# A change to a kernel

A Trainium2 kernel in raw Bass. Each change is traced through the code before it is run; then its result is given, and at the end why.

## The inputs

The reference program's inputs, by name, type and shape:

~~~text
L0_attn_x: float32 [2, 1024, 128]
L0_attn_wq: float32 [16, 64, 128]
L0_attn_wk: float32 [16, 64, 128]
L0_attn_wv: float32 [16, 64, 128]
L0_attn_wo: float32 [128, 1024]
L0_ffn_Wqkv: float32 [6, 128, 3072]
L0_ffn_q_scale: float32 [6, 64]
L0_ffn_k_scale: float32 [6, 64]
L0_ffn_Wo: float32 [6, 1024, 128]
L0_ffn_ln_g: float32 [6, 128]
L0_ffn_ln_b: float32 [6, 128]
L0_ffn_W1: float32 [6, 128, 682]
L0_ffn_b1: float32 [6, 682]
L0_ffn_W2: float32 [6, 341, 128]
L0_ffn_b2: float32 [6, 128]
L1_attn_norm_w: float32 [128]
L1_attn_Wq: float32 [128, 1024]
L1_attn_Wkv: float32 [128, 2048]
L1_attn_Wo: float32 [1024, 128]
L1_attn_q_gamma: float32 [16, 64]
L1_attn_k_gamma: float32 [16, 64]
L1_ffn_router_w: float32 [16, 128]
L1_ffn_bias: float32 [16]
L1_ffn_gate_w: float32 [16, 128, 128]
L1_ffn_up_w: float32 [16, 128, 128]
L1_ffn_down_w: float32 [16, 128, 128]
L1_ffn_sh_gate_w: float32 [128, 256]
L1_ffn_sh_up_w: float32 [128, 256]
L1_ffn_sh_down_w: float32 [256, 128]
~~~

## The kernel

This version passes the check below. Parts that the changes do not touch are left out, as marked.

~~~python
from contextlib import ExitStack
import numpy as np
import concourse.bass as bass
from concourse import mybir
from concourse.alu_op_type import AluOpType as ALU
F32 = mybir.dt.float32
F32R = mybir.dt.float32r
BF16 = mybir.dt.bfloat16
ACT = mybir.ActivationFunctionType
AX = mybir.AxisListType
P = 128
B, S, D = 2, 1024, 128
N = B * S
NT = N // P
H, DH = 16, 64
# ... lines 16 to 21 left out
CH = 512
# ... lines 23 to 32 left out
START = 4
def spread(ap, axis, n):
    a = ap.unsqueeze(axis)
    shape = list(a.shape)
    shape[axis] = n
    return a.broadcast_to(shape)
class Chain:
    def __init__(self, engine, sem, start=0):
        self.engine, self.sem, self.start, self.count = engine, sem, start, 0
    def link(self, instruction):
        instruction.then_inc(self.sem, 1)
        self.count += 1
        self.engine.wait_ge(self.sem, self.start + self.count)
# ... lines 46 to 54 left out
    def sb(name, shape, dt=F32):
        return ctx.enter_context(nc.sbuf_tensor(prefix + name, shape, dt))
# ... lines 57 to 68 left out
def load_and_norm(nc, m, d):
    with ExitStack() as ctx:
        sb, ps, sem = tensors(ctx, nc, "n0_")
# ... lines 72 to 84 left out
        def _(sp):
# ... lines 86 to 90 left out
            sp.dma_start(m.rot_base[:, :, :, :], d["rot_base"]).then_inc(const_in, 16)
# ... lines 92 to 95 left out
        def _(pool):
# ... lines 97 to 103 left out
            for b in range(B):
                nc.gpsimd.tensor_tensor(m.rot[:, b * 8:b * 8 + 8, :, :], m.rot_base[:, :, :, :],
                                        spread(m.rot_scale[:, :, :], 1, 8), ALU.mult).then_inc(zeros, 1)
# ... lines 107 to 110 left out
        def _(dve):
# ... lines 112 to 116 left out
            for t in range(NT):
                nc.vector.tensor_scalar(xn[:, t, :], m.x[:, t, :], mv[:, t, 0:1], rstd[:, t:t + 1],
                                        ALU.subtract, ALU.mult).then_inc(xn_ready, 1)
# ... lines 120 to 138 left out
def causal_attention(nc, m, d):
    TB = S // P
    STEPS = [(b, qi, e) for b in range(B) for qi in range(TB) for e in range(2)]
    NS = len(STEPS)
    PER_CHUNK = 8
# ... lines 144 to 149 left out
    with ExitStack() as ctx:
        sb, ps, sem = tensors(ctx, nc, "a0_")
# ... lines 152 to 166 left out
        names = ("w_in wo_in proj_ps q_ready k_ready v_ready s_ps max_done exp_done dchain norm_done t_ps "
                 "ev_act ev_dve pv_ps ot_ready wo_ps acc_done").split()
        (w_in, wo_in, proj_ps, q_ready, k_ready, v_ready, s_ps, max_done, exp_done, dchain, norm_done, t_ps,
# ... lines 170 to 175 left out
        def _(sp):
            with sp.Fori(0, PAIRS) as g:
                sp.wait_ge(proj_ps, START + g * 12)
                sp.dma_start(w[:, :, :], d["a_wqkv"][bass.ds(g, 1)].rearrange("g d x f -> (g d) x f")).then_inc(w_in, 16)
                sp.wait_ge(wo_ps, START + g * CHUNKS)
                sp.dma_start(wo[:, :], d["a_wo"][bass.ds(g, 1)].rearrange("g f d -> (g f) d")).then_inc(wo_in, 16)
        @block.tensor
        def _(pe):
# ... lines 184 to 207 left out
            def values(g, c):
                b, qc = c // 2, c % 2
                done = first_group[PER_CHUNK * (c + 1)]
                pe.wait_ge(ev_act, START + g * (NG // 2) + (done + 1) // 2)
                pe.wait_ge(ev_dve, START + g * (NG // 2) + done // 2)
# ... lines 213 to 220 left out
            def project(g, c):
                pe.wait_ge(ot_ready, START + g * CHUNKS + c + 1)
                pe.wait_ge(acc_done, START + g * CHUNKS + c)
                if c == 0:
                    pe.wait_ge(wo_in, START + (g + 1) * 16)
                nc.tensor.matmul(psW[:, :], wo[:, :], OT[:, :], start=True, stop=True).then_inc(wo_ps, 1)
            with pe.Fori(0, PAIRS) as g:
                pe.wait_ge(w_in, START + (g + 1) * 16)
                pe.wait_ge(exp_done, START + g * NS)
                for i in range(NCH):
                    for x in range(3):
# ... lines 232 to 243 left out
                        last.then_inc(proj_ps, 1)
# ... lines 245 to 259 left out
        def copy_out(engine, g, r, copy, done):
# ... lines 261 to 263 left out
            engine.wait_ge(t_ps, START + g * NG + r + 1)
            if c >= 2:
                engine.wait_ge(pv_ps, START + g * CHUNKS + c - 1)
            copy(probT[:, c % 2, e, k0:k0 + n, (qi % 4) * P:(qi % 4 + 1) * P],
                 psT[:, r % 2, 0:n * P].rearrange("p (k q) -> p k q", q=P)).then_inc(done, 1)
        @block.scalar
        def _(act):
            def copy(out, in_):
# ... lines 272 to 276 left out
            with act.Fori(0, PAIRS) as g:
                for i in range(NCH):
                    act.wait_ge(proj_ps, START + g * 12 + 3 * i + 1)
                    nc.scalar.activation(QT[:, i * CH:(i + 1) * CH], bank(3 * i), ACT.Copy, scale=DH ** -0.5)\
                        .then_inc(q_ready, 1)
                    act.wait_ge(proj_ps, START + g * 12 + 3 * i + 3)
                    nc.scalar.activation(V[:, 4 * i:4 * i + 4, :], bank(3 * i + 2).rearrange("p (t f) -> p t f", f=P),
                                         ACT.Copy).then_inc(v_ready, 1)
                for s in range(NS + 3):
                    if s % PER_CHUNK == 6 and s > PER_CHUNK:
                        heads_out(g, s // PER_CHUNK - 1)
                    if s >= 3:
                        for r in range(first_group[s - 3], first_group[s - 2]):
                            if r % 2 == 0:
                                copy_out(act, g, r, copy, ev_act)
# ... lines 292 to 300 left out
        def _(dve):
# ... lines 302 to 307 left out
            with dve.Fori(0, PAIRS) as g:
                for i in range(NCH):
                    dve.wait_ge(proj_ps, START + g * 12 + 3 * i + 2)
                    nc.vector.tensor_copy(KT[:, i * CH:(i + 1) * CH], bank(3 * i + 1)).then_inc(k_ready, 1)
                for s in range(NS + 3):
# ... lines 313 to 323 left out
                    if 1 <= s <= NS:
# ... lines 325 to 329 left out
                        nc.vector.tensor_scalar(prob[:, q, 0:keys], prob[:, q, 0:keys], rinv[:, q:q + 1], None,
                                                ALU.mult).then_inc(norm_done, 1)
                add_out(g, CHUNKS - 1)
def windowed_layers(nc, m, d):
    with ExitStack() as ctx:
        sb, ps, sem = tensors(ctx, nc, "b_")
        k = Memory()
        k.w_qkv = sb("w_qkv", [P, 3 * H * DH])
# ... lines 338 to 342 left out
        k.v = sb("v", [P, 2, 2, PAIRS * DH])
# ... lines 344 to 364 left out
class WindowAttention:
    NAMES = ("xs_ready v_ps k_ps q_ps sq_done rot_done ss_done khat_done v_ready win_even win_odd tr_ps tr_act s_ps "
# ... lines 367 to 369 left out
    def __init__(self, ctx, nc, k):
        sb, ps, sem = tensors(ctx, nc, "ba_")
        self.sems = [sem(name) for name in self.NAMES]
        (self.xs_ready, self.v_ps, self.k_ps, self.q_ps, self.sq_done, self.rot_done, self.ss_done, self.khat_done,
# ... lines 374 to 377 left out
    def emit(self, nc, m, d, k, layer):
        with ExitStack() as ctx:
            sb, ps, _ = tensors(ctx, nc, "bt_")
            W = H * DH
# ... lines 382 to 386 left out
            rn = sb("rn", [P, 2, H])
            hat = sb("hat", [P, 2, 2, W])
            QT = sb("QT", [P, PAIRS, P])
            win = sb("win", [P, 2, P // WIN, PAIRS * DH])
# ... lines 391 to 396 left out
            o = sb("o", [P, PAIRS, 2, DH])
# ... lines 398 to 415 left out
            def normed(engine, u, x):
                engine.tensor_tensor(hat[:, u, 1 - x, :].rearrange("p (hp e f) -> p e hp f", e=2, f=DH),
                                     t1[:, x, :].rearrange("p (e hp f) -> p e hp f", e=2, f=DH),
                                     spread(rn[:, x, :].rearrange("p (e hp) -> p e hp", e=2), 3, DH),
                                     ALU.mult).then_inc(s.khat_done, 1)
            block = ctx.enter_context(nc.Block())
            @block.sync
            def _(sp):
# ... lines 424 to 426 left out
                sp.dma_start(m.rot_scale[:, :, :], d["rot_scale"][bass.ds(layer + 1, 1)].rearrange("l a f -> (l a f)")
                             .partition_broadcast(P).rearrange("p (a f) -> p a f", f=DH)).then_inc(k.ffn_in, 16)
# ... lines 429 to 444 left out
            def _(pe):
                def project(n, u, what, first="v"):
                    ps_, third, done = {"v": (psA, 2, s.v_ps), "k": (psB, 1, s.k_ps), "q": (psA, 0, s.q_ps)}[what]
                    if what == first:
# ... lines 449 to 457 left out
                    last.then_inc(done, 1)
# ... lines 459 to 471 left out
                def hat_turn(dst, u, x, g):
                    transpose4(dst, lambda j: hat[:, u, x, (4 * g + j) * P:(4 * g + j + 1) * P])
                def scores(n, u):
                    pe.wait_ge(s.tr_act, START + layer * NACT + (4 if isinstance(n, int) and n == 0 else 2 + 8 * n))
# ... lines 476 to 490 left out
                def band_of(n):
                    b = m.band[:, bass.ds(n, 1), :] if not isinstance(n, int) else m.band[:, n:n + 1, :]
                    return b.broadcast_to([P, PAIRS, 2 * WIN])
                def values(n, u):
# ... lines 495 to 497 left out
                    for hp in range(PAIRS):
                        for e in range(2):
                            for w in range(P // WIN):
                                c = e * BANK + hp * DH
                                last = nc.tensor.matmul(
                                    psD[WIN * w:WIN * (w + 1), c:c + DH],
                                    probT[64 * e:64 * e + 64, hp, WIN * w:WIN * (w + 1)],
                                    win[64 * e:64 * e + 64, u, w, hp * DH:(hp + 1) * DH],
# ... lines 506 to 537 left out
                for n in range(2):
                    for what in "kvq":
                        project(n, n, what, first="k")
# ... lines 541 to 553 left out
            def _(act):
# ... lines 555 to 560 left out
                def square(n, what):
                    x = {"k": 0, "q": 1}[what]
                    act.wait_ge(s.k_ps if x == 0 else s.q_ps, START + base + n + 1)
                    if not isinstance(n, int):
                        act.wait_ge(s.ss_done, START + 2 * (base + n) + x - 1)
                    elif n == 1:
                        act.wait_ge(s.ss_done, START + 2 * base + x + 1)
# ... lines 568 to 615 left out
            def _(dve):
                def shift(n, u):
# ... lines 618 to 620 left out
                    nc.vector.tensor_scalar(xs[64:P, u, 0:1], m.xa[64:P, bass.ds(at, 1)],
                                            m.keep[64:P, bass.ds(n, 1)], None, ALU.mult).then_inc(s.xs_ready, 1)
                def rotate(n, u, what):
                    x = {"k": 0, "q": 1}[what]
                    src = (psB if x == 0 else psA)[:, :].rearrange("p (h c f) -> p h c f", c=2, f=DH // 2)
                    dve.wait_ge(s.sq_done, START + 2 * (base + n) + x + 1)
                    dve.wait_ge(s.khat_done, START + 2 * base + (2 * (n - 1) + x + 1 if not isinstance(n, int) or n >= 1
# ... lines 628 to 630 left out
                    cos = spread(table[:, a, :], 1, H)
                    sin = spread(table[:, a + 1, :].rearrange("p (c f) -> p c f", c=2), 1, H)
                    nc.vector.tensor_tensor(t1[:, x, :].rearrange("p (h f) -> p h f", f=DH),
                                            src.rearrange("p h c f -> p h (c f)"), cos, ALU.mult)
                    nc.vector.tensor_tensor(t2[:, x, :].rearrange("p (h c f) -> p h c f", c=2, f=DH // 2),
                                            src[:, :, ::-1, :], sin, ALU.mult).then_inc(s.rot_done, 1)
                def norms(n, what, link):
                    x = {"k": 0, "q": 1}[what]
                    link(n, nc.vector.tensor_reduce(ss[:, x, :], sq[:, x, :].rearrange("p (h f) -> p h f", f=DH), AX.X, ALU.add))
                    nc.vector.tensor_scalar(ss[:, x, :], ss[:, x, :], 1e-24, None, ALU.max).then_inc(s.ss_done, 1)
                def halo(n, u):
                    dve.wait_ge(s.tr_act, START + layer * NACT + 4 + 8 * n - 12)
                    dve.wait_ge(s.s_ps, START + base + n - 1)
                    nc.vector.tensor_scalar(k.KT[:, u, :, 0:WIN], k.KT[:, 1 - u, :, P:P + WIN],
                                            m.keep[:, bass.ds(n, 1)], None, ALU.mult).then_inc(s.halo_done, 1)
                def subtract_maximum(n, link):
# ... lines 647 to 650 left out
                    nc.vector.tensor_tensor(sc[:, :].rearrange("p (h j) -> p h j", j=2 * WIN), scores,
                                            spread(mx[:, :], 2, 2 * WIN), ALU.subtract).then_inc(s.sub_done, 1)
                def iteration(n, u, projecting, last):
# ... lines 654 to 669 left out
                    nc.vector.tensor_tensor(o[:, :, :, :].rearrange("p h e f -> p e h f"),
                                            psD[:, :].rearrange("p (e h f) -> p e h f", e=2, f=DH),
                                            spread(rr[:, :].rearrange("p (e h) -> p e h", e=2), 3, DH),
                                            ALU.mult).then_inc(s.norm_done, 1)
# ... lines 674 to 684 left out
                done = [0]
                def link0(n, ins):
                    ins.then_inc(s.dchain, 1)
                    done[0] += 1
                    dve.wait_ge(s.dchain, START + layer * (CPT * NT + 2) + done[0])
# ... lines 690 to 695 left out
                for x in range(2):
                    dve.wait_ge(s.pchain, START + 2 * (2 * base + x) + 2)
                    normed(nc.vector, 0, x)
# ... lines 699 to 703 left out
                nc.vector.tensor_scalar(k.KT[:, 1, :, 0:WIN], k.KT[:, 0, :, P:P + WIN], m.keep[:, 1:2], None,
                                        ALU.mult).then_inc(s.halo_done, 1)
# ... lines 706 to 712 left out
            def _(pool):
                def finish(n, u, what):
                    x = {"k": 0, "q": 1}[what]
                    count = 2 * (base + n) + x
                    pool.wait_ge(s.ss_done, START + count + 1)
                    nc.gpsimd.tensor_tensor(rn[:, x, :], ss[:, x, :], m.minus_half[:, 0:H], ALU.pow).then_inc(s.pchain, 1)
# ... lines 719 to 721 left out
                    if not isinstance(n, int):
                        pool.wait_ge(s.tr_ps, START + layer * NTURN + 4 + 9 * (n - 2))
                    normed(nc.gpsimd, u, x)
                for x in range(2):
                    pool.wait_ge(s.ss_done, START + 2 * base + x + 1)
                    nc.gpsimd.tensor_tensor(rn[:, x, :], ss[:, x, :], m.minus_half[:, 0:H], ALU.pow)\
# ... lines 728 to 734 left out
class GatedFfn:
    NAMES = "xs_ready f_ps stat_done rstd_done xn_ready b_ps xnT_ready ga_ps gelu_done h_done y_ps y_done rot_done dchain".split()
    def __init__(self, ctx, nc, k):
        sb, ps, sem = tensors(ctx, nc, "bf_")
# ... lines 739 to 741 left out
    def emit(self, nc, m, d, k, layer):
        with ExitStack() as ctx:
# ... lines 744 to 836 left out
            def _(dve):
                def shift(c):
                    first = c * CH + 1
# ... lines 840 to 842 left out
                    nc.vector.tensor_copy(xs[64:P, c % 2, skip:CH], m.xb[64:P, first - 1 + skip:first + CH - 1])
                    nc.vector.tensor_copy(xs[0:64, c % 2, :], m.xb[0:64, first:first + CH]).then_inc(s.xs_ready, 1)
# ... lines 845 to 856 left out
                def normalise(c):
# ... lines 858 to 860 left out
                    for t in range(T):
                        last = nc.vector.tensor_scalar(xn[:, t, :], psF[:, t * P:(t + 1) * P], mv[:, t, 0:1],
                                                       rstd[:, t:t + 1], ALU.subtract, ALU.mult)
                    last.then_inc(s.xn_ready, 1)
                def gated(c, i):
# ... lines 866 to 870 left out
                    nc.vector.scalar_tensor_tensor(out=h[0:width, c % 2, i, :], in0=psG[0:width, n % 2, 0, :],
                                                   scalar=k.cols[0:width, 3 + i:4 + i], in1=gel[0:width, n % 2, :],
                                                   op0=ALU.add, op1=ALU.mult).then_inc(s.h_done, 1)
# ... lines 874 to 900 left out
            def _(pool):
# ... lines 902 to 906 left out
                for b in range(B):
                    nc.gpsimd.tensor_tensor(m.rot[:, b * 8:b * 8 + 8, :, :], m.rot_base[:, :, :, :],
                                            spread(m.rot_scale[:, :, :], 1, 8), ALU.mult).then_inc(s.rot_done, 1)
def second_norm(nc, m, d):
    with ExitStack() as ctx:
        sb, ps, sem = tensors(ctx, nc, "n1_")
# ... lines 913 to 986 left out
        @block.gpsimd
        def _(pool):
            for i, out in enumerate((rstd, rrms)):
                pool.wait_ge(stat_done, i + 1)
                nc.gpsimd.tensor_tensor(out[:, :], eps_sum[:, :], m.minus_half[:, 0:NT], ALU.pow).then_inc(pow_done, 1)
        @block.vector
        def _(dve):
            chain = Chain(dve, dchain)
            v = nc.vector
            chain.link(v.tensor_tensor(m.branchT[:, :], m.branchT[:, :], m.xa[:, 1:1 + N], ALU.add))
            for c in range(NCH):
                dve.wait_ge(x_ps, T4 * (c + 1))
                tiles = slice(T4 * c, T4 * (c + 1))
                last = v.tensor_tensor(m.x[:, tiles, :], m.x[:, tiles, :],
                                       psX[:, c, :].rearrange("p (t f) -> p t f", f=D), ALU.add)
            chain.link(last)
            norm_statistics(nc, dve, chain.link, m.x, stats, mv, NT)
            v.tensor_scalar(eps_sum[:, :], mv[:, :, 1], LN_EPS, None, ALU.add).then_inc(stat_done, 1)
            dve.wait_ge(pow_done, 1)
            for t in range(NT):
                last = v.tensor_scalar(xn[:, t, :], m.x[:, t, :], mv[:, t, 0:1], rstd[:, t:t + 1],
                                       ALU.subtract, ALU.mult)
            last.then_inc(xn_ready, 1)
            dve.wait_ge(xn_ready, 1)
            chain.link(v.tensor_tensor(xr[:, :, :], xn[:, :, :], xn[:, :, :], ALU.mult))
            chain.link(v.tensor_reduce(ms[:, :], xr[:, :, :], AX.X, ALU.add))
            v.tensor_scalar(eps_sum[:, :], ms[:, :], 1.0 / D, RMS_EPS, ALU.mult, ALU.add).then_inc(stat_done, 1)
            dve.wait_ge(pow_done, 2)
            v.tensor_tensor(xr[:, :, :], xn[:, :, :], spread(rrms[:, :], 2, D), ALU.mult).then_inc(xn_ready, 1)
            def ranks(x, n):
                big = [P, NT, n, n]
                a = above[:, 0:NT * n * n].rearrange("p (t i j) -> p t i j", i=n, j=n)
                q = equal[:, 0:NT * n * n].rearrange("p (t i j) -> p t i j", i=n, j=n)
                mine, other = spread(x, 3, n), spread(x, 2, n)
                v.tensor_tensor(a, other, mine, ALU.is_gt)
                chain.link(v.tensor_tensor(q, other, mine, ALU.is_equal))
                chain.link(v.tensor_tensor(q, q, spread(lower[:, 0:n, 0:n], 1, NT), ALU.mult))
                chain.link(v.tensor_tensor(a, a, q, ALU.add))
                chain.link(v.tensor_reduce(rank[:, 0:NT * n].rearrange("p (t i) -> p t i", i=n), a, AX.X, ALU.add))
            dve.wait_ge(in_, 64)
            dve.wait_ge(score_done, 1)
            chain.link(v.tensor_tensor(s[:, :, :], score[:, :, :], spread(bias[:, :], 1, NT), ALU.add))
            by_pair = s[:, :, :].rearrange("p t (g c a) -> p (t g) c a", g=GROUPS, a=2)
            v.tensor_tensor(pair_max[:, :, :], by_pair[:, :, :, 0], by_pair[:, :, :, 1], ALU.max)
            chain.link(v.tensor_tensor(pair_min[:, :, :], by_pair[:, :, :, 0], by_pair[:, :, :, 1], ALU.min))
            v.tensor_tensor(top[:, :], pair_max[:, :, 0], pair_max[:, :, 1], ALU.max)
            v.tensor_tensor(second[:, :], pair_max[:, :, 0], pair_max[:, :, 1], ALU.min)
            chain.link(v.tensor_tensor(pair_min[:, :, 0], pair_min[:, :, 0], pair_min[:, :, 1], ALU.max))
            chain.link(v.tensor_tensor(second[:, :], second[:, :], pair_min[:, :, 0], ALU.max))
            chain.link(v.tensor_tensor(gscore[:, :, :].rearrange("p t g -> p (t g)"), top[:, :], second[:, :], ALU.add))
            ranks(gscore[:, :, :], GROUPS)
            rank_g = rank[:, 0:NT * GROUPS].rearrange("p (t i) -> p t i", i=GROUPS)
            chain.link(v.tensor_scalar(gsel[:, :, :], rank_g, float(TOP_GROUPS), None, ALU.is_lt))
            chain.link(v.tensor_scalar(gout[:, :, :], gsel[:, :, :], -1.0, None, ALU.add))
            by_group = masked[:, :, :].rearrange("p t (g c) -> p (t g) c", g=GROUPS)
            flat = gsel[:, :, :].rearrange("p t g -> p (t g)"), gout[:, :, :].rearrange("p t g -> p (t g)")
            chain.link(v.tensor_tensor(by_group, s[:, :, :].rearrange("p t (g c) -> p (t g) c", g=GROUPS),
                                       spread(flat[0], 2, E // GROUPS), ALU.mult))
            chain.link(v.tensor_tensor(by_group, by_group, spread(flat[1], 2, E // GROUPS), ALU.add))
            ranks(masked[:, :, :], E)
            chain.link(v.tensor_scalar(masked[:, :, :], rank[:, :].rearrange("p (t i) -> p t i", i=E), float(TOP_K),
                                       None, ALU.is_lt))
            chain.link(v.tensor_tensor(masked[:, :, :], masked[:, :, :], score[:, :, :], ALU.mult))
            chain.link(v.tensor_reduce(wsum[:, :], masked[:, :, :], AX.X, ALU.add))
            chain.link(v.tensor_scalar(wsum[:, :], wsum[:, :], 1e-20, None, ALU.add))
            chain.link(v.reciprocal(wsum[:, :], wsum[:, :]))
            chain.link(v.tensor_scalar(wsum[:, :], wsum[:, :], ROUTE_SCALE, None, ALU.mult))
            v.tensor_tensor(m.combine[:, 0:E, :].rearrange("p e t -> p t e"), masked[:, :, :],
                            spread(wsum[:, :], 2, E), ALU.mult)
            v.memset(m.combine[:, E:NE, :], 1.0)
def capped_attention(nc, m, d):
    TB = S // P
    NS = B * TB * 2
    NJ = NS // 2
    with ExitStack() as ctx:
        sb, ps, sem = tensors(ctx, nc, "c_")
        gamma = sb("gamma", [P, PAIRS + 1, 4])
        factor = sb("factor", [P, PAIRS + 1, 4])
        fac = sb("fac", [P, 4])
        w = sb("w", [P, 3 * P])
# ... lines 1067 to 1073 stand in the diff
        K_hi = sb("K_hi", [P, 2, N], F32R)
        K_lo = sb("K_lo", [P, 2, N], F32R)
        th = sb("th", [P, 4, S])
# ... lines 1077 to 1091 stand in the diff
        block = ctx.enter_context(nc.Block())
        def prepared(g, b):
            return 2 * g + 1 + b, (1 - b) * TB
        EARLY = {2: [0, 1], 3: [4, 5]}
        LATE = {2: [2, 3], 3: [6, 7]}
        TURNS = [(0, 0), (0, 1), (1, 0), (1, 1)]
        SHIFT = 2
        @block.sync
        def _(sp):
            sp.dma_start(gamma[:, :, :], d["c_gamma"].rearrange("a p x -> p a x")).then_inc(g_in, 16)
            sp.dma_start(w[:, :], d["c_wqkv"][0].rearrange("d x f -> d (x f)")).then_inc(w_in, 16)
            with sp.Fori(0, PAIRS) as g:
                sp.wait_ge(wo_ps, START + g * 2 * B)
                sp.dma_start(wo[:, :], d["c_wo"][bass.ds(g, 1)].rearrange("g f d -> (g f) d")).then_inc(wo_in, 16)
                sp.wait_ge(proj_ps, START + (g + 1) * NT)
                sp.dma_start(w[:, :], d["c_wqkv"][bass.ds(g + 1, 1)].rearrange("g d x f -> (g d) (x f)"))\
                    .then_inc(w_in, 16)
            sp.wait_ge(g_in, START + 16)
            sp.wait_ge(w_in, START + (PAIRS + 1) * 16)
            sp.wait_ge(wo_in, START + PAIRS * 16)
        @block.tensor
        def _(pe):
            def scores(g, s):
                b, kt, e = s % NS // (2 * TB), s // 2 % TB, s % 2
                if s % (2 * TB) == 0:
                    half = 2 * g + s // (2 * TB)
                    pe.wait_ge(lo_done, START + 8 * half + 6)
                pe.wait_ge(tanh_done, START + g * NS + s - 1)
                keys = slice(b * S + kt * P, b * S + (kt + 1) * P)
                for K in (K_hi, K_lo):
                    for c in range(2):
                        last = nc.tensor.matmul(psS[:, e, c * BANK:(c + 1) * BANK], K[:, e, keys],
                                                Q[:, e, b * S + c * BANK:b * S + (c + 1) * BANK],
                                                start=K is K_hi, stop=K is K_lo)
                last.then_inc(st_ps, 1)
            def values(g, j):
                b, kt = j // TB % B, j % TB
                pe.wait_ge(exp_done, START + g * NS + 2 * j + 2)
                if kt == 0:
                    pe.wait_ge(ot_ready, START + g * 2 * B + 2 * (j // TB))
                for c in range(2):
                    for e in range(2):
                        last = nc.tensor.matmul(psO[64 * e:64 * e + 64, c * BANK:(c + 1) * BANK],
                                                raw[:, b * TB + kt, 2 * P + 64 * e:2 * P + 64 * e + 64],
                                                prob[:, (2 * j + e) % 4, c * BANK:(c + 1) * BANK],
                                                start=kt == 0, stop=kt == TB - 1)
                last.then_inc(pv_ps, 1)
            def sums(g, b):
                half, _ = prepared(g, b)
                pe.wait_ge(lo_done, START + 8 * half + 8)
                pe.wait_ge(acc_done, START + g * NS + (b + 1) * 2 * TB)
                for c, out in enumerate((psL, psW)):
                    for e in range(2):
                        last = nc.tensor.matmul(out[64 * e:64 * e + 64, :], m.ones[:, 0:64],
                                                acc[b][:, e, c * BANK:(c + 1) * BANK], start=True, stop=True)
                    last.then_inc(sum_ps, 1)
            def project_out(g, b):
                if b == 0:
                    pe.wait_ge(wo_in, START + (g + 1) * 16)
                for c, out in enumerate((psL, psW)):
                    pe.wait_ge(ot_ready, START + g * 2 * B + 2 * b + c + 1)
                    for t in range(4):
                        last = nc.tensor.matmul(out[:, t * P:(t + 1) * P], OT[:, (4 * c + t) * P:(4 * c + t + 1) * P],
                                                wo[:, :], start=True, stop=True)
                    last.then_inc(wo_ps, 1)
            def project_in(g, b, t):
                half, first = prepared(g, b)
                if t == 0:
                    pe.wait_ge(lo_done, START + 8 * half)
                    pe.wait_ge(add_done, START + 2 * (half - 1))
                    if b == 1:
                        pe.wait_ge(w_in, START + (g + 2) * 16)
                if t >= 2:
                    pe.wait_ge(raw_ready, START + TB * half + t - 1)
                nc.tensor.matmul((psW, psL)[t % 2][:, 0:3 * P], m.xrT[:, (first + t) * P:(first + t + 1) * P], w[:, :],
                                 start=True, stop=True).then_inc(proj_ps, 1)
# ... lines 1168 to 1181 stand in the diff
                project_in(-1, 1, t)
            for n in range(4):
                transposes(-1, 1, n)
            scores(0, 0)
            scores(0, 1)
            def key_tile(g, j, start):
                b, kt = j // TB, j % TB
                scores(g, 2 * j + 2)
                for t in EARLY.get(kt, []):
                    project_in(g, b, t)
                if kt in (5, 6):
                    transposes(g, b, 2 * kt - 10)
                if kt != 1 and j > 0:
                    values(g, j - 1)
                scores(g, 2 * j + 3)
                if kt == 0 and j > 0:
                    sums(g, b - 1)
                if kt == 1:
                    values(g, j - 1)
                    if not start:
                        project_out(g, b - 1)
                for t in LATE.get(kt, []):
                    project_in(g, b, t)
                if kt in (5, 6):
                    transposes(g, b, 2 * kt - 9)
            for j in range(SHIFT):
                key_tile(0, j, True)
            with pe.Fori(0, PAIRS) as g:
                for j in range(SHIFT, NJ + SHIFT):
                    key_tile(g, j, False)
            for c in range(2):
                for e in range(2):
                    nc.tensor.matmul(psO[64 * e:64 * e + 64, c * BANK:(c + 1) * BANK], m.identb[:, 0:64],
                                     m.band[:, 0:BANK // (2 * WIN), :], start=False, stop=True)
        @block.scalar
        def _(act):
            def tanh(g, s):
                act.wait_ge(st_ps, START + g * NS + s + 1)
                act.wait_ge(exp_done, START + g * NS + s - 3)
                nc.scalar.activation(th[:, s % 4, :], psS[:, s % 2, :], ACT.Tanh, scale=1.0 / SOFTCLAMP)\
                    .then_inc(tanh_done, 1)
            def exponential(g, s):
                act.wait_ge(tanh_done, START + g * NS + s + 1)
                act.wait_ge(pv_ps, START + g * NJ + (s - 4) // 2 + 1)
                act.wait_ge(acc_done, START + g * NS + s - 3)
                nc.scalar.activation(prob[:, s % 4, :], th[:, s % 4, :], ACT.Exp,
                                     scale=SOFTCLAMP * DH ** -0.5).then_inc(exp_done, 1)
            def raw_out(g, b, t):
                half, first = prepared(g, b)
                act.wait_ge(proj_ps, START + TB * half + t + 1)
                nc.scalar.activation(raw[:, first + t, :], (psW, psL)[t % 2][:, 0:3 * P], ACT.Copy)\
                    .then_inc(raw_ready, 1)
            def split_hi(g, b, n):
                half, first = prepared(g, b)
                i, x = TURNS[n]
                if n == 0 and b == 1:
                    act.wait_ge(factor_done, START + g + 3)
                tokens = slice((first + 4 * i) * P, (first + 4 * i + 4) * P)
                for e in range(2):
                    act.wait_ge(h_ps, START + 8 * half + 2 * n + e + 1)
                    nc.scalar.activation((Q, K_hi)[x][:, e, tokens], (psW, psL)[e][:, :], ACT.Copy,
                                         scale=fac[:, 2 * x + e:2 * x + e + 1]).then_inc(hi_done, 1)
            for t in range(TB):
                raw_out(-1, 1, t)
            for n in range(4):
                split_hi(-1, 1, n)
            tanh(0, 0)
            tanh(0, 1)
            exponential(0, 0)
            def key_tile(g, j):
                b, kt = j // TB, j % TB
                if kt in (6, 7):
                    split_hi(g, b, 2 * kt - 11)
                tanh(g, 2 * j + 2)
                exponential(g, 2 * j + 1)
                for t in EARLY.get(kt, []):
                    raw_out(g, b, t)
                if kt in (5, 6):
                    split_hi(g, b, 2 * kt - 10)
                tanh(g, 2 * j + 3)
                exponential(g, 2 * j + 2)
                for t in LATE.get(kt, []):
                    raw_out(g, b, t)
            for j in range(SHIFT):
                key_tile(0, j)
# ... lines 1267 to 1277 stand in the diff
                half, first = prepared(g, b)
                pool.wait_ge(ss_done, START + 2 * half + i + 1)
                tiles = slice(first + 4 * i, first + 4 * i + 4)
                nc.gpsimd.tensor_tensor(rn[:, tiles, :], ss[:, tiles, :],
# ... lines 1282 to 1289 stand in the diff
                for b in range(B):
                    for i in range(2):
                        norms(g, b, i)
        @block.vector
        def _(dve):
            v = nc.vector
            def squares(g, b, i):
                half, first = prepared(g, b)
                chain = Chain(dve, dchain, START + 4 * half + 2 * i)
                tiles = slice(first + 4 * i, first + 4 * i + 4)
                dve.wait_ge(raw_ready, START + TB * half + 4 * i + 4)
                qk = raw[:, tiles, 0:2 * P]
                chain.link(v.tensor_tensor(sq[:, :, :], qk, qk, ALU.mult))
                chain.link(v.tensor_reduce(ss[:, tiles, :], sq[:, :, :].rearrange("p t (h f) -> p t h f", f=DH),
                                           AX.X, ALU.add))
                v.tensor_scalar(ss[:, tiles, :], ss[:, tiles, :], 1e-24, None, ALU.max).then_inc(ss_done, 1)
# ... lines 1306 to 1313 stand in the diff
                    .then_inc(factor_done, 1)
            def split_lo(g, b, n):
                half, first = prepared(g, b)
                i, x = TURNS[n]
                tokens = slice((first + 4 * i) * P, (first + 4 * i + 4) * P)
                for e in range(2):
                    rows = slice(64 if x == 0 else 0, P)
                    dve.wait_ge(hi_done, START + 8 * half + 2 * n + e + 1)
                    v.scalar_tensor_tensor(out=(Q, K_lo)[x][rows, e, tokens], in0=(psW, psL)[e][rows, :],
                                           scalar=fac[rows, 2 * x + e:2 * x + e + 1],
                                           in1=(Q, K_hi)[x][rows, e, tokens], op0=ALU.mult, op1=ALU.subtract)\
                        .then_inc(lo_done, 1)
            def accumulate(g, s):
                kt, e = s // 2 % TB, s % 2
                dve.wait_ge(exp_done, START + g * NS + s + 1)
                a = acc[s // (2 * TB) % B]
                if kt == 0:
                    dve.wait_ge(sum_ps, START + g * 2 * B + s // (2 * TB) * 2 - 2)
                    v.tensor_copy(a[:, e, :], prob[:, s % 4, :]).then_inc(acc_done, 1)
                else:
                    dve.wait_ge(acc_done, START + g * NS + s - 1)
                    v.tensor_tensor(a[:, e, :], a[:, e, :], prob[:, s % 4, :], ALU.add).then_inc(acc_done, 1)
            def reciprocals(g, b):
                for c, sums in enumerate((psL, psW)):
                    dve.wait_ge(sum_ps, START + g * 2 * B + 2 * b + c + 1)
                    v.reciprocal(rec[:, c, :], sums[:, :]).then_inc(rec_done, 1)
            def divide(g, b):
                first = START + g * 2 * B + 2 * b
                dve.wait_ge(wo_ps, first)
                dve.wait_ge(pv_ps, START + g * NJ + (b + 1) * TB)
                for c in range(2):
                    dve.wait_ge(rec_done, first + c + 1)
                    v.tensor_tensor(OT[:, c * BANK:(c + 1) * BANK], psO[:, c * BANK:(c + 1) * BANK],
                                    rec[:, c, :], ALU.mult).then_inc(ot_ready, 1)
            def add_out(g, b):
                for c, out in enumerate((psL, psW)):
                    dve.wait_ge(wo_ps, START + g * 2 * B + 2 * b + c + 1)
                    tiles = slice(b * TB + 4 * c, b * TB + 4 * c + 4)
                    v.tensor_tensor(m.x[:, tiles, :], m.x[:, tiles, :],
                                    out[:, :].rearrange("p (t f) -> p t f", f=D), ALU.add).then_inc(add_done, 1)
            dve.wait_ge(g_in, START + 16)
            v.tensor_scalar(factor[:, :, :], gamma[:, :, :], 1.0, DH ** 0.5, ALU.add, ALU.mult).then_inc(factor_done, 1)
            dve.wait_ge(factor_done, START + 1)
            v.tensor_copy(fac[:, :], factor[:, 0, :]).then_inc(factor_done, 1)
            for i in range(2):
                squares(-1, 1, i)
            for n in range(4):
                if n % 2 == 0:
                    second_copy(-1, 1, n // 2)
                split_lo(-1, 1, n)
            accumulate(0, 0)
            def key_tile(g, j, start):
                b, kt = j // TB, j % TB
                if kt == 3:
                    squares(g, b, 0)
                if kt == 4:
                    squares(g, b, 1)
                    second_copy(g, b, 0)
                if kt in (6, 7):
                    split_lo(g, b, 2 * kt - 11)
                if kt == 0 and j > 0:
                    reciprocals(g, b - 1)
                if kt == 5:
                    accumulate(g, 2 * j + 1)
                    split_lo(g, b, 0)
                elif kt == 6:
                    second_copy(g, b, 1)
                    accumulate(g, 2 * j + 1)
                    split_lo(g, b, 2)
                else:
                    accumulate(g, 2 * j + 1)
                if kt == 0 and j > 0:
                    divide(g, b - 1)
                accumulate(g, 2 * j + 2)
                if kt == 1 and not start:
                    add_out(g, b - 1)
                if j == TB:
                    factors(g)
            for j in range(SHIFT):
                key_tile(0, j, True)
# ... lines 1394 to 1396 left out
def experts(nc, m, d, out):
    with ExitStack() as ctx:
        sb, ps, sem = tensors(ctx, nc, "e_")
# ... lines 1400 to 1410 left out
        w_in = (w_in_even, w_in_odd)
# ... lines 1412 to 1414 left out
        def _(sp):
            def load(i, u):
                e = 2 * i + u
                sp.dma_start(w_gu[:, u, :, :], d["e_gate_up"][bass.ds(e, 1)].rearrange("e d x f -> (e d) x f"))\
                    .then_inc(w_in[u], 16)
                sp.dma_start(w_down[:, u, :], d["e_down"][bass.ds(e, 1)].rearrange("e f d -> (e f) d"))\
                    .then_inc(w_in[u], 16)
# ... lines 1422 to 1433 left out
        def _(pe):
            def gate_up(i, c):
                u = c // NCH
                if c % NCH == 0:
                    pe.wait_ge(w_in[u], START + (i + 1) * 32)
# ... lines 1439 to 1464 left out
        def _(dve):
            v = nc.vector
            def add(i, c):
                dve.wait_ge(y_ps, START + PER * i + c + 1)
                for t in range(4):
                    tile = (c % NCH) * 4 + t
                    last = v.scalar_tensor_tensor(out=m.x[:, tile, :], in0=psY[:, c % 2, t * P:(t + 1) * P],
                                                  scalar=weight[:, c // NCH, tile:tile + 1], in1=m.x[:, tile, :],
                                                  op0=ALU.mult, op1=ALU.add)
                last.then_inc(y_done, 1)
            with dve.Fori(0, NE // 2) as i:
# ... lines 1476 to 1480 left out
                for c in range(PER):
# ... lines 1482 to 1484 left out
                    v.tensor_tensor(hT[:, c % 2, :], psU[:, c % 2, :], sg[:, c % 2, :], ALU.mult).then_inc(h_done, 1)
# ... lines 1486 to 1488 left out
def persistent(ctx, nc):
    sb, _, _ = tensors(ctx, nc, "")
# ... lines 1491 to 1503 left out
    m.rot_base = sb("rot_base", [P, S // P, 4, DH])
    m.rot_scale = sb("rot_scale", [P, 4, DH])
    m.rot = sb("rot", [P, NT, 4, DH])
# ... lines 1507 to 1510 left out
def shape_constants():
# ... lines 1512 to 1523 left out
    half = np.arange(0, DH, 2, dtype=np.float32)
    inv_freq = (1.0 / np.float32(10000.0) ** (half / np.float32(DH))).astype(np.float32)
    t = np.arange(S, dtype=np.float32)
    freqs = (t[:, None] * inv_freq[None, :]).astype(np.float32).astype(np.float64)
    base = ((half + np.float32(0.4 * DH)) / np.float32(1.4 * DH)).astype(np.float32)
# ... lines 1529 to 1535 left out
    tabs = np.stack([a.reshape(S, DH) for a in tabs], axis=1).astype(np.float32)
    c["rot_base"] = np.ascontiguousarray(tabs.reshape(S // P, P, 4, DH).transpose(1, 0, 2, 3))
    c["lower"] = (np.arange(E)[None, :] < np.arange(E)[:, None]).astype(np.float32)
    return c
def laid_out(i):
# ... lines 1541 to 1549 left out
    def swapped(s):
        return np.concatenate([s[:, DH // 2:], s[:, :DH // 2]], axis=1)
    qs, ks = f["L0_ffn_q_scale"], f["L0_ffn_k_scale"]
    a["rot_scale"] = again(np.stack([qs, swapped(qs), ks, swapped(ks)], axis=1))
    w = f["L0_ffn_Wqkv"].reshape(LAYERS, D, 3, PAIRS, 2, DH).transpose(0, 1, 2, 4, 3, 5)
    a["b_wqkv"] = again(w.reshape(LAYERS, D, 3 * H * DH))
# ... lines 1556 to 1566 left out
    gamma = np.stack([f["L1_attn_q_gamma"].reshape(PAIRS, 2, DH), f["L1_attn_k_gamma"].reshape(PAIRS, 2, DH)], axis=1)
    a["c_gamma"] = again(np.tile(gamma.reshape(PAIRS, 4, DH).transpose(0, 2, 1), (1, 2, 1)))
# ... lines 1569 to 1597 left out
~~~

## The check

Each version is built for the chip and then run in the instruction-level simulator with its race detector on. The run must end, and the outputs must be finite and agree with the reference within bounds. A version can fail by a data race, a semaphore race, a deadlock, NaN or inf, wrong values, a read of memory that it has not written, or a refusal by the build. The simulator fills memory that was never written with NaN and refuses most reads of bytes that still belong to an earlier tile.

## Change 1, to the kernel above

~~~diff
--- before.py
+++ after.py
@@ -1067,7 +1067,6 @@
         wo = sb("wo", [P, D])
         raw = sb("raw", [P, NT, 3 * P])
         sq = sb("sq", [P, 4, 2 * P])
-        hat = sb("hat", [P, 4, 4, 2, DH])
         ss = sb("ss", [P, NT, 4])
         rn = sb("rn", [P, NT, 4])
         Q = sb("Q", [P, 2, N], F32R)
@@ -1077,15 +1076,16 @@
         prob = sb("prob", [P, 4, S])
         tables = m.rot[:, :, :, :].rearrange("p n a f -> p (n a f)")
         acc = [a.rearrange("p (e q) -> p e q", e=2) for a in (tables[:, 0:2 * S], m.branchT[:, :])]
+        hat = [sb("hat", [P, 4, 4, 2, DH]), m.rot_base[:, :, :, :].rearrange("p a b f -> p (a b f)").rearrange("p (t h c f) -> p t h c f", h=4, c=2, f=DH)]
         rec = tables[:, 2 * S:3 * S].rearrange("p (c q) -> p c q", c=2)
         OT = tables[:, 3 * S:4 * S]
         psS = ps("psS", [P, 2, S])
         psO = ps("psO", [P, S])
         psL = ps("psL", [P, BANK])
         psW = ps("psW", [P, BANK])
-        names = ("g_in w_in wo_in proj_ps raw_ready ss_done rn_done hat_done h_ps hi_done lo_done st_ps tanh_done "
+        names = ("g_in w_in wo_in proj_ps raw_ready ss_done rn_done hat_pool hat_dve h_ps hi_done lo_done st_ps tanh_done "
                  "exp_done acc_done pv_ps sum_ps rec_done ot_ready wo_ps add_done dchain factor_done").split()
-        (g_in, w_in, wo_in, proj_ps, raw_ready, ss_done, rn_done, hat_done, h_ps, hi_done, lo_done, st_ps, tanh_done,
+        (g_in, w_in, wo_in, proj_ps, raw_ready, ss_done, rn_done, hat_pool, hat_dve, h_ps, hi_done, lo_done, st_ps, tanh_done,
          exp_done, acc_done, pv_ps, sum_ps, rec_done, ot_ready, wo_ps, add_done, dchain, factor_done) = sems = \
             [sem(name) for name in names]
         start_semaphores(nc, m, sems)
@@ -1168,14 +1168,15 @@
             def transposes(g, b, n):
                 half, first = prepared(g, b)
                 i, x = TURNS[n]
-                pe.wait_ge(hat_done, START + 4 * half + 2 * i + 2)
+                pe.wait_ge(hat_pool, START + 2 * half + i + 1)
+                pe.wait_ge(hat_dve, START + 2 * half + i + 1)
                 if n == 0:
                     pe.wait_ge(raw_ready, START + TB * (half + 1))
                 for e, out in enumerate((psW, psL)):
                     if n >= 1:
                         pe.wait_ge(lo_done, START + 8 * half + 2 * n - 1 + e)
                     for t in range(4):
-                        head = hat[:, t, 2 * x + e, :, :].rearrange("p c f -> p (c f)")
+                        head = hat[i][:, t, 2 * x + e, :, :].rearrange("p c f -> p (c f)")
                         last = nc.tensor.transpose(out[:, t * P:(t + 1) * P], head, m.ident[:, :])
                     last.then_inc(h_ps, 1)
             for t in range(TB):
@@ -1267,11 +1268,11 @@
             with act.Fori(0, PAIRS) as g:
                 for j in range(SHIFT, NJ + SHIFT):
                     key_tile(g, j)
-        def normed(engine, first, i):
+        def normed(engine, copy, done, first, i):
             tiles = slice(first + 4 * i, first + 4 * i + 4)
-            engine.tensor_tensor(hat[:, :, :, 0 if engine is nc.gpsimd else 1, :],
+            engine.tensor_tensor(hat[i][:, :, :, copy, :],
                                  raw[:, tiles, 0:2 * P].rearrange("p t (h f) -> p t h f", f=DH),
-                                 spread(rn[:, tiles, :], 3, DH), ALU.mult).then_inc(hat_done, 1)
+                                 spread(rn[:, tiles, :], 3, DH), ALU.mult).then_inc(done, 1)
         @block.gpsimd
         def _(pool):
             def norms(g, b, i):
@@ -1282,8 +1283,9 @@
                                         m.minus_half[:, 0:16].rearrange("p (t h) -> p t h", h=4), ALU.pow)\
                     .then_inc(rn_done, 1)
                 pool.wait_ge(rn_done, START + 2 * half + i + 1)
-                pool.wait_ge(h_ps, START + 8 * half + 4 * i)
-                normed(nc.gpsimd, first, i)
+                if not (isinstance(g, int) and g < 0):
+                    pool.wait_ge(h_ps, START + 8 * (half - 1) + 4 * i + 4)
+                normed(nc.gpsimd, 0, hat_pool, first, i)
             for i in range(2):
                 norms(-1, 1, i)
             with pool.Fori(0, PAIRS) as g:
@@ -1306,8 +1308,9 @@
             def second_copy(g, b, i):
                 half, first = prepared(g, b)
                 dve.wait_ge(rn_done, START + 2 * half + i + 1)
-                dve.wait_ge(h_ps, START + 8 * half + 4 * i)
-                normed(v, first, i)
+                if not (isinstance(g, int) and g < 0):
+                    dve.wait_ge(h_ps, START + 8 * (half - 1) + 4 * i + 4)
+                normed(v, 1, hat_dve, first, i)
             def factors(g):
                 dve.wait_ge(hi_done, START + 16 * (g + 1))
                 v.tensor_copy(fac[:, :], factor[:, bass.ds(g + 1, 1), :].rearrange("p g x -> p (g x)"))\
~~~

### Trace

1. The diff, hunk by hunk.
 - Hunk 1 drops the single `hat = sb("hat", [P, 4, 4, 2, DH])`, 2048 fp32 or 8 KiB per partition.
 - Hunk 2 makes `hat` a two-entry list. Entry 0 is the same SBUF tensor, and entry 1 is a view of `m.rot_base`. Semaphore `hat_done` becomes `hat_pool` and `hat_dve`.
 - Hunk 3, in `transposes`, has two waits in place of one, and the read is `hat[i][...]`.
 - Hunk 4 makes `normed` take `copy` and `done` and write `hat[i]`.
 - Hunk 5, Pool `norms`: the `h_ps` wait is lowered by 4 and skipped for a Python `g < 0`.
 - Hunk 6, Vector `second_copy`: the same two edits.

2. Shape and space. `m.rot_base` is `[P, S // P, 4, DH]` = [128, 8, 4, 64], 2048 elements per partition. The view is split with h=4, c=2, f=64, so one t step is 512 and t = 2048 / 512 = 4. That equals the shape of entry 0, with steps 512, 128, 64, 1. Both are F32 by the default of `sb`, and both start at partition 0. Flattening followed by splitting is how `tables` and `acc` are already formed. Partition stays dim 0. SBUF growth is zero.

3. Is the index `i` always a Python integer? `norms(-1, 1, i)` and the Pool loop use Python ranges. `second_copy` is called with `n // 2`, 0 or 1. `transposes` takes it from `TURNS[n]`. List indexing is legal everywhere. Both printed calls of `normed` have five arguments in the new order: `(nc.gpsimd, 0, hat_pool, first, i)` and `(v, 1, hat_dve, first, i)`. The old choice gave copy 0 to Pool and 1 to Vector, which is kept.

4. Is `m.rot_base` still wanted by someone? Its printed writer is the load in `load_and_norm`. Its printed readers are the two Pool products into `m.rot`, one in `load_and_norm` and one in `GatedFfn.emit`. Both are in stages that precede capped attention, in other blocks. `m.rot` is itself overwritten here as `acc[0]`, `rec` and `OT`, so its source tables have no remaining purpose. No printed line of `second_norm`, `capped_attention` or `experts` reads `rot_base`. The stage order and the block exit are in lines left out. The same boundary already has to separate the `m.rot` writes of `GatedFfn` from the `acc[0]` writes here, so nothing printed suggests an overlap.

5. Increment counts. `prepared` gives half 0 for (-1, 1), 1 for (0, 0), 2 for (0, 1), and 16 for (7, 1) if `PAIRS` is 8. Pool increments `hat_pool` once per `norms`, two per half. Vector increments `hat_dve` once per `second_copy`, also two per half.
 - Half 0, i=0: PE waits START+1 on each, met by the first increment.
 - Half 0, i=1: START+2, the second.
 - Half 2, i=0: START+5, the fifth, which is the i=0 write of half 2.
 - Half 16, i=1: START+34, the last of 17 pairs.
 Each wait names exactly the write it needs. Each semaphore has one incrementing engine.

6. Would the old combined counter have mattered? With two buffers Pool can write i=1 before Vector has written i=0, and a sum of 2 could then come from Pool alone. The split counters remove that ambiguity, so no wait can be met by the wrong engine's increment.

7. Write after read on the two buffers. PE runs n = 0..3 with two `h_ps` increments each. n=0 and 1 read `hat[0]`; n=2 and 3 read `hat[1]`. After n=1 of half k the count is START+8k+4; after n=3 it is START+8k+8. A writer in half k waits for `START + 8 * (half - 1) + 4 * i + 4`.
 - Half 1, i=0: START+4, both `hat[0]` turns of half 0 complete.
 - Half 1, i=1: START+8, both `hat[1]` turns complete.
 - Half 2, i=0: START+12, the end of n=1 in half 1.
 - Half 16, i=1: START+128, the end of half 15.
 Increments sit on the last transpose of each group of four, and the Trainium skill's TensorE page states that matmuls complete in program order. The reads are therefore finished.

8. The skipped wait. It is skipped only for `isinstance(g, int) and g < 0`, half 0, where each buffer gets its first use. The starting Vector `key_tile(0, j, True)` has j = 0, 1, hence kt 0 and 1, and calls no `second_copy`. In the loops `g` is the loop value, so the wait is emitted with half at least 1. `half - 1` in such an expression already occurs in the `add_done` wait.

9. Did the stronger `h_ps` wait protect `rn`? Pool writes `rn[:, tiles, :]` before its `h_ps` wait. The same tiles return two halves later. Before half k+2, Pool has passed norms(k+1, i=1), which waited START+8k+8. PE reached that only after `hat_dve` START+2k+2, so Vector's reads of `rn` for half k are complete. Pool's own reads are covered by `hat_pool`. This closes.

10. Did it protect `raw`? ACT rewrites `raw` tiles two halves later, after `proj_ps`. `project_in` at t=0 waits `lo_done` START+8*half, meaning all splits of the preceding halves. Those follow `hi_done`, `h_ps` and both hat semaphores, so all `normed` reads of `raw` are past. The forward direction also holds: `squares` waits `raw_ready` START+8*half+4*i+4 before producing `ss_done`, which Pool awaits. For i=1 the tiles 4 to 7 are covered on both engines.

11. `ss` reuse. Vector rewrites `ss` for half k+2 after `raw_ready` of that half, behind the same chain of `lo_done`, so Pool's pow reads from half k are finished. The Pool read of its own fresh `rn` keeps `pool.wait_ge(rn_done, ...)`.

12. PSUM in `transposes`. Writes to psW and psL keep `raw_ready` START+TB*(half+1) at n=0 and `lo_done` afterwards. An earlier arrival of hat data cannot bypass these. With half=1, n=2, e=0 the wait is START+11, the psW split of n=1, as before.

13. Could it deadlock? Each `h_ps` target is lower by 4 than before (8*half + 4*i against 8*half - 4 + 4*i), and the hat waits ask for the same pair of writes. No instruction was moved. Vector at kt=4 needs `rn_done` from Pool, which needs `ss_done` from `squares` issued earlier on Vector, and the previous half's turns. No new cycle arises.

14. Added semaphore. `names` and the tuple both grow from 23 to 24 in the same order, and `start_semaphores` takes the whole list. Its body is left out; the printed call handles `hat_pool` and `hat_dve` as it does the others.

15. Weighing. The riskiest new access is the write of `hat[1]` over `m.rot_base`: its old contents have no later printed reader. Its reuse per half is closed by `wait_ge(h_ps, START + 8 * (half - 1) + 4 * i + 4)`. The relaxed wait loses no ordering on `rn`, `raw` or `ss`. What remains is unseen use of `rot_base` or a semaphore budget, neither indicated. The forecast is that the version passes.

Verdict before the run: it passes the check (chance of passing: 92 in 100).

### Result

The version passed the check.

## Why change 1 passed

A near version failed with a semaphore race:

~~~text
SemaphoreRace: Pool (I-5784) increments semaphore 185:c_hat_done from 6 to 7 and is not ordered after PE (I-4608)'s wait for it >= 6, which can be met by DVE (I-5861) (incremented it to 5) and also by this update: on hardware the wait may pass after either.
~~~

From that version to this one:

~~~diff
--- before.py
+++ after.py
@@ -1084,7 +1084,7 @@
         psL = ps("psL", [P, BANK])
         psW = ps("psW", [P, BANK])
-        names = ("g_in w_in wo_in proj_ps raw_ready ss_done rn_done hat_done h_ps hi_done lo_done st_ps tanh_done "
+        names = ("g_in w_in wo_in proj_ps raw_ready ss_done rn_done hat_pool hat_dve h_ps hi_done lo_done st_ps tanh_done "
                  "exp_done acc_done pv_ps sum_ps rec_done ot_ready wo_ps add_done dchain factor_done").split()
-        (g_in, w_in, wo_in, proj_ps, raw_ready, ss_done, rn_done, hat_done, h_ps, hi_done, lo_done, st_ps, tanh_done,
+        (g_in, w_in, wo_in, proj_ps, raw_ready, ss_done, rn_done, hat_pool, hat_dve, h_ps, hi_done, lo_done, st_ps, tanh_done,
          exp_done, acc_done, pv_ps, sum_ps, rec_done, ot_ready, wo_ps, add_done, dchain, factor_done) = sems = \
             [sem(name) for name in names]
@@ -1169,5 +1169,6 @@
                 half, first = prepared(g, b)
                 i, x = TURNS[n]
-                pe.wait_ge(hat_done, START + 4 * half + 2 * i + 2)
+                pe.wait_ge(hat_pool, START + 2 * half + i + 1)
+                pe.wait_ge(hat_dve, START + 2 * half + i + 1)
                 if n == 0:
                     pe.wait_ge(raw_ready, START + TB * (half + 1))
@@ -1268,9 +1269,9 @@
                 for j in range(SHIFT, NJ + SHIFT):
                     key_tile(g, j)
-        def normed(engine, first, i):
+        def normed(engine, copy, done, first, i):
             tiles = slice(first + 4 * i, first + 4 * i + 4)
-            engine.tensor_tensor(hat[i][:, :, :, 0 if engine is nc.gpsimd else 1, :],
+            engine.tensor_tensor(hat[i][:, :, :, copy, :],
                                  raw[:, tiles, 0:2 * P].rearrange("p t (h f) -> p t h f", f=DH),
-                                 spread(rn[:, tiles, :], 3, DH), ALU.mult).then_inc(hat_done, 1)
+                                 spread(rn[:, tiles, :], 3, DH), ALU.mult).then_inc(done, 1)
         @block.gpsimd
         def _(pool):
@@ -1283,7 +1284,7 @@
                     .then_inc(rn_done, 1)
                 pool.wait_ge(rn_done, START + 2 * half + i + 1)
-                if not isinstance(g, int):
+                if not (isinstance(g, int) and g < 0):
                     pool.wait_ge(h_ps, START + 8 * (half - 1) + 4 * i + 4)
-                normed(nc.gpsimd, first, i)
+                normed(nc.gpsimd, 0, hat_pool, first, i)
             for i in range(2):
                 norms(-1, 1, i)
@@ -1308,7 +1309,7 @@
                 half, first = prepared(g, b)
                 dve.wait_ge(rn_done, START + 2 * half + i + 1)
-                if not isinstance(g, int):
+                if not (isinstance(g, int) and g < 0):
                     dve.wait_ge(h_ps, START + 8 * (half - 1) + 4 * i + 4)
-                normed(v, first, i)
+                normed(v, 1, hat_dve, first, i)
             def factors(g):
                 dve.wait_ge(hi_done, START + 16 * (g + 1))
~~~

The riskiest point is PE's entry into `transposes`. With one `hat`, Pool's `i = 1` write waited for `h_ps` at `START + 8 * half + 4 * i`. That put it after the turns reading `i = 0`, and so after PE's wait on `hat_done`. Two buffers lower that target by 4 and skip it in half 0, so Pool may finish `i = 1` while Vector still writes copy 1 of `hat[0]`.

The near version kept one `hat_done` and `START + 4 * half + 2 * i + 2`. With `START = 4`, half 0 and `i = 0`, this is the `>= 6` in the message. DVE made the count 5, and Pool's 6 to 7 is ordered neither after the wait nor after DVE's increment. The Pool update is likely the `i = 1` product, since the message names only ids. Two Pool increments alone could meet 6, letting PE read copy 1 unwritten.

Here `normed` increments `hat_pool` or `hat_dve`, and PE waits `START + 2 * half + i + 1` on each. Each counter has one incrementing engine, and each target names exactly its write. The deciding rule is behind the message: a wait must not be satisfiable by an increment that it did not count and that is ordered neither after the wait nor after the increments that it counted. Reuse is held by `START + 8 * (half - 1) + 4 * i + 4`: half 1 waits START+4 and START+8, the last reads of `hat[0]` and `hat[1]`.

On a chip. No chip run of this version is shown, and a pass in the simulator leaves that open.

The trace in hindsight. The forecast was right. Steps 5 and 6 decided it: two increments per half on each semaphore, and a combined sum of 2 that Pool alone could reach; the near version's message confirms that hazard. Step 7 closed the buffer reuse and steps 9 to 11 what the weaker wait might have exposed. Steps 4 and 14 rested on left-out lines (stage order, block exit, `start_semaphores`), and step 5 assumed `PAIRS` is 8. The pass settles, for the simulator, the doubts over `rot_base` and the semaphore budget.

To carry over. When a shared buffer is split in two and the reuse wait is relaxed, check whether that wait also ordered the increments of a semaphore fed by two engines; if it did, count each engine on its own semaphore.
